# A change to a kernel

A Trainium2 kernel in raw Bass. Each change is traced through the code before it is run; then its result is given, and at the end why.

## The inputs

From the reference program:

~~~python
kernel_name = 'mk_xattn_ffn_d4_seqx_r8_f9d2dc'
~~~

The reference program's inputs, by name, type and shape:

~~~text
x: float32 [16, 128, 256]
ctx_2048: float32 [16, 128, 256]
fside_S2_0: float32 [128]
mask_SxS2_bc0: bool [128, 128]
mask_BxS2_bk0: bool [16, 128]
L0_xattn_Wq: float32 [256, 256]
L0_xattn_bq: float32 [256]
L0_xattn_Wk: float32 [64, 256]
L0_xattn_bk: float32 [64]
L0_xattn_Wv: float32 [64, 256]
L0_xattn_bv: float32 [64]
L0_xattn_Wo: float32 [256, 256]
L0_xattn_bo: float32 [256]
L0_ffn_w_gate: float32 [1024, 256]
L0_ffn_w_up: float32 [1024, 256]
L0_ffn_w_down: float32 [256, 1024]
L1_xattn_k: float32 [16, 256]
L1_ffn_w_norm: float32 [256]
L1_ffn_w_router: float32 [256, 32]
L1_ffn_w_gate: float32 [32, 256, 176]
L1_ffn_w_up: float32 [32, 256, 176]
L1_ffn_w_down: float32 [32, 176, 256]
L1_ffn_sw_gate: float32 [256, 704]
L1_ffn_sw_up: float32 [256, 704]
L1_ffn_sw_down: float32 [704, 256]
L1_ffn_w_shared_gate: float32 [256, 1]
L2_xattn_Wq: float32 [256, 256]
L2_xattn_Wk: float32 [64, 256]
L2_xattn_Wv: float32 [64, 256]
L2_xattn_Wfc: float32 [256, 256]
L2_xattn_bfc: float32 [256]
L2_ffn_Wr: float32 [16, 256]
L2_ffn_bias: float32 [16]
L2_ffn_Wg: float32 [16, 256, 128]
L2_ffn_Wu: float32 [16, 256, 128]
L2_ffn_Wd: float32 [16, 128, 256]
L2_ffn_sWg: float32 [256, 128]
L2_ffn_sWu: float32 [256, 128]
L2_ffn_sWd: float32 [128, 256]
L3_ffn_gate_kernel: float32 [256, 8]
L3_ffn_wi_0: float32 [8, 256, 256]
L3_ffn_wi_1: float32 [8, 256, 256]
L3_ffn_wo: float32 [8, 256, 256]
~~~

## The kernel

This version passes the check below. Parts that the changes do not touch are left out, as marked.

~~~python
import itertools
from contextlib import ExitStack, contextmanager
import numpy as np
import concourse.bass as bass
from concourse import mybir
P = 128
B = 16
T = B * P
D = 256
KC = D // P
H, HD = 32, 8
G = 8
# ... lines 13 to 63 left out
def after(t, n):
    return not isinstance(t, int) or t >= n
def ahead(t, n, total=B):
    return not isinstance(t, int) or t + n < total
EPS_Q = float(np.float32(1e-5))
FF = 1024
NF = FF // P
# ... lines 71 to 78 left out
class Core:
    def __init__(self, nc, ctx, dram):
# ... lines 81 to 108 left out
        self.ffn_raw = [self.sb(f"ffn_raw{n}", [P, KC * FF], F32, self.early) for n in range(3)]
        self.had = self.sb("had_matrix", [P, P], F32, self.early)
        self.w_int = [self.sb(f"w_int{n}", [P, KC * FF], BF16, self.early) for n in range(3)]
        self.w_sum = self.sb("w_sum", [P, 6], F32, self.early)
        self.w_all = self.sb("w_all", [P, P, 6], F32, self.early)
        self.w_mean, self.w_scale = (self.sb(n, [P, 3], F32, self.early) for n in ("w_mean", "w_scale"))
# ... lines 115 to 128 left out
    def sb(self, name, shape, dt=F32, ctx=None):
        return (ctx or self.ctx).enter_context(self.nc.sbuf_tensor(name, shape, dt))
# ... lines 131 to 166 left out
def normalise(dve, core, out, b):
    return dve.tensor_scalar(out, core.xt(b), core.stats[:, bass.ds(b, 1), 0], core.rstd[:, bass.ds(b, 1)],
                             ALU.subtract, ALU.mult)
# ... lines 170 to 173 left out
def load_inputs(core):
    nc, dram = core.nc, core.dram
    with core.stage() as st:
# ... lines 177 to 202 left out
        def _(act):
            act.wait_ge(s["kv_put"], 1)
            act.activation(a["kvT0"][:, :], ps_kv[:, 0:P], ACT.Identity, bias=a["bias_kv"][:, :]).then_inc(s["kv_done"], 1)
# ... lines 206 to 237 left out
def load_ahead(core, sp, b):
    if b < 3:
        for half in range(2):
            sp.dma_start(core.ffn_raw[b][:, half * FF:half * FF + FF],
                         core.dram[("l0f_wg", "l0f_wu", "l0f_wd")[b]][:, half * FF:half * FF + FF]).then_inc(core.ffn_in[b], 16)
# ... lines 243 to 251 left out
def hold_experts(core, name, ctx):
    E, FE = EXPERTS[name]
    FCH = min(FE, P)
    core.experts[name] = (core.sb(f"{name}_w_gu_all", [P, E * KC * 2 * FE], F32, ctx),
                          core.sb(f"{name}_w_d_all", [FCH, E * (FE // FCH) * D], F32, ctx))
def load_experts(core, sp, name):
    w_gu_all, w_d_all = core.experts[name]
    E = EXPERTS[name][0]
# ... lines 260 to 263 left out
def gqa_attention(core, name, w, masked):
    nc, dram = core.nc, core.dram
    with core.stage() as st:
        held_sb, held_sem = (core.first_sb, core.first_sem) if masked else (core.second_sb, core.second_sem)
        def sb(n, shape, dt=F32):
            if n in held_sb:
                return held_sb[n]
            return core.sb(f"{name}_{n}", shape, dt, st)
# ... lines 272 to 284 left out
        xn = sb("xn", [P, D])
# ... lines 286 to 302 left out
        (w_in, const_done, mask_done, xn_done, xnT_put, xnT_done, q_put, q_done, kv_put, kv_done, k_out,
         k_spread, v_put, v_done, s_put, max_done, exp_done, t_put, t_done_v, t_done_a, pv_put, o_done, r_put, attn_done,
         a_put, a_done, y_put, y_read, rstd_done) = (sem(n) for n in (
             "w_in", "const_done", "mask_done", "xn_done", "xnT_put", "xnT_done", "q_put", "q_done",
# ... lines 307 to 330 left out
        def _(sp):
# ... lines 332 to 345 left out
            def turn(b, u):
                keep_k(b, u)
                if ahead(b, 2):
# ... lines 349 to 377 left out
        def _(pool):
# ... lines 379 to 382 left out
            for u in range(2):
                pool.memset(v_aug[u][:, :], 0.0).then_inc(const_done, 1)
            pool.wait_ge(const_done, 2)
            for u in range(2):
                pool.memset(v_places(u)[:, :, :, HD], 1.0).then_inc(const_done, 1)
# ... lines 388 to 399 left out
            def quantise(step):
# ... lines 401 to 405 left out
                if part == 0:
                    pool.tensor_scalar(raw, raw, core.w_scale[:, n:n + 1], MAGIC, ALU.mult, ALU.add)
                elif part == 1:
                    pool.tensor_scalar(raw, raw, MAGIC + 1.0, MAGIC - 1.0, ALU.min, ALU.max)
                else:
                    pool.tensor_scalar(core.w_int[n][:, :], raw, -MAGIC, 1.0, ALU.add, ALU.mult)
# ... lines 412 to 424 left out
        def _(dve):
            def sum_weights(n, half):
                dve.wait_ge(core.ffn_in[n], 16 * (half + 1))
                dve.tensor_reduce(core.w_sum[:, 2 * n + half:2 * n + half + 1], core.ffn_raw[n][:, half * FF:half * FF + FF],
                                  AX.X, ALU.add, apply_absolute_value=True).then_inc(sum_done, 1)
            def mean_weights():
                dve.wait_ge(core.sums_in, 16)
                dve.tensor_reduce(core.w_mean[:, :], core.w_all[:, :, :].rearrange("p q (n h) -> p n q h", h=2), AX.XY, ALU.add)
            def scale_weights():
                dve.drain()
                dve.tensor_scalar(core.w_mean[:, :], core.w_mean[:, :], 1.0 / (D * FF), 1e-5, ALU.mult, ALU.max)
                dve.drain()
                dve.reciprocal(core.w_scale[:, :], core.w_mean[:, :]).then_inc(scale_done, 1)
            def xn_of(b):
# ... lines 439 to 441 left out
                normalise(dve, core, xn[:, :], b).then_inc(xn_done, 1)
# ... lines 443 to 454 left out
            def weigh(b, u):
                dve.wait_ge(r_put, b + 1)
                o = ps_o[:, :].rearrange("p (h e) -> p h e", h=H)
                dve.reciprocal(recip[:, :], o[:, :, HD])
# ... lines 459 to 481 left out
            def batch(b, u):
                if ahead(b, 2):
# ... lines 484 to 549 left out
        def _(act):
            def copy_xnT(b):
# ... lines 552 to 556 left out
                act.activation(xnT[:, :, :].rearrange("p c t -> p (c t)"), ps_io[:, 0:D], ACT.Copy)\
                    .then_inc(xnT_done, 1)
            def copy_kv(b, u):
# ... lines 560 to 563 left out
                if masked:
                    act.activation(kvT[u][:, :], ps_io[:, D:D + P], ACT.Identity, bias=bias_kv[:, :]).then_inc(kv_done, 1)
                else:
                    act.activation(kvT[u][:, :], ps_io[:, D:D + P], ACT.Copy).then_inc(kv_done, 1)
            def copy_q(b, u):
# ... lines 569 to 571 left out
                for c in range(KC):
                    src = ps_io[:, D + c * P:D + c * P + P]
                    if masked:
                        act.activation(qT[u][:, c, :], src, ACT.Identity, bias=bias_q[:, c:c + 1]).then_inc(q_done, 1)
                    else:
                        act.activation(qT[u][:, c, :], src, ACT.Copy).then_inc(q_done, 1)
            def copy_v(b, u):
# ... lines 579 to 581 left out
                act.activation(v_places(u)[:, :, :, 0:HD],
                               ps_io[:, 0:G * HD].rearrange("p (c j d) -> p c j d", c=KC, j=4), ACT.Copy).then_inc(v_done, 1)
            def exps(b, c):
                for j in range(4):
# ... lines 586 to 589 left out
                    for r in range(R):
                        last = act.activation(prob[4 * c + j][:, r * P:r * P + P], ps_s[j][:, r * P:r * P + P], ACT.Exp,
                                              bias=neg_max[:, j, r:r + 1])
                    last.then_inc(exp_done, 1)
            def copy_probT(b, c, j):
# ... lines 595 to 599 left out
                act.activation(probT[4 * c + j][:, :], ps_t[j % 2][:, :], ACT.Copy).then_inc(t_done_a, 1)
            def copy_o(b):
# ... lines 602 to 604 left out
                act.activation(o_sb[:, :], ps_o[:, :], ACT.Copy).then_inc(o_done, 1)
            def batch(b, u):
                exps(b, 0)
                if ahead(b, 1):
# ... lines 609 to 615 left out
                if ahead(b, 2):
# ... lines 617 to 620 left out
            act.wait_ge(const_done, 4)
# ... lines 622 to 631 left out
        def _(pe):
            def turn_xn(b):
# ... lines 634 to 642 left out
                for c in range(KC):
                    last = pe.transpose(ps_io[:, c * P:c * P + P], xn[:, c * P:c * P + P], core.ident[:, :])
# ... lines 645 to 710 left out
            def turn_attn(b, u):
                pe.wait_ge(attn_done, b + 1)
                if ahead(b, 2):
# ... lines 714 to 727 left out
            def batch(b, u):
# ... lines 729 to 738 left out
                if ahead(b, 1):
# ... lines 740 to 753 left out
                if ahead(b, 1):
                    masks(b + 1, 0, 1 - u, 0)
                if ahead(b, 2):
# ... lines 757 to 759 left out
                if ahead(b, 1):
# ... lines 761 to 763 left out
                if ahead(b, 1):
# ... lines 765 to 767 left out
                if ahead(b, 1):
# ... lines 769 to 792 left out
def channel_attention(core, name):
    nc, dram = core.nc, core.dram
    CH, CD = 8, 16
    with core.stage() as st:
        def sb(n, shape, dt=F32):
            return core.sb(f"{name}_{n}", shape, dt, st)
# ... lines 799 to 802 left out
        xn, shift = [sb(f"xn{u}", [P, D]) for u in range(2)], sb("shift", [P, B])
# ... lines 804 to 819 left out
        (const_done, combined, var_done, q_spread, v_done, s_put, max_done, exp_done, t_put, t_done_v, t_done_a, pv_put, o_done,
         r_put, attn_done, a_put, x_done) = (sem(n) for n in (
             "const_done", "combined", "var_done", "q_spread", "v_done", "s_put", "max_done", "exp_done", "t_put",
# ... lines 823 to 843 left out
        def _(pool):
            for u in range(2):
                pool.memset(v_aug[u][:, :, :, :], 0.0).then_inc(const_done, 1)
            pool.wait_ge(const_done, 2)
            for u in range(2):
                pool.memset(v_aug[u][:, :, :, CD], 1.0).then_inc(const_done, 1)
            pool.memset(eps_pair[:, 0:1], 0.0).then_inc(const_done, 1)
            pool.memset(eps_pair[:, 1:2], LN_EPS).then_inc(const_done, 1)
# ... lines 852 to 876 left out
            def spread(b, u):
                if b >= READY:
                    find_rstd(b, b + 1)
                pool.tensor_scalar(xn[u][:, :], core.xt(b), core.rstd[:, b:b + 1], shift[:, b:b + 1], ALU.mult, ALU.add)
# ... lines 881 to 883 left out
                pool.tensor_tensor(q_head[u][:, :, :], xn[u][:, :].unsqueeze(1).broadcast_to([P, 2, D]),
# ... lines 885 to 900 left out
        def _(dve):
# ... lines 902 to 918 left out
            def weigh(b, u, c):
                dve.wait_ge(r_put, b * 2 + c + 1)
                o = ps_o[:, :].rearrange("p (m h e) -> p m h e", m=2, h=4)
                dve.reciprocal(recip[:, :, :], o[:, :, :, CD])
# ... lines 923 to 948 left out
            def batch(b, u):
                look = after(b, READY - 2) and ahead(b, 2)
# ... lines 951 to 962 left out
            dve.wait_ge(const_done, 6)
# ... lines 964 to 976 left out
        def _(act):
            def values(b, u):
# ... lines 979 to 981 left out
                act.activation(v_aug[u][:, :, :, 0:CD], ctxT[u][:, :, :].rearrange("p c (h d) -> p c h d", h=CH),
                               ACT.Copy).then_inc(v_done, 1)
            def exps(b, c, j):
# ... lines 985 to 988 left out
                for m in range(2):
                    last = act.activation(prob[4 * c + j][:, m * D:m * D + D], ps_s[j][:, m * D:m * D + D], ACT.Exp,
                                          bias=neg_max[:, j, m:m + 1])
                last.then_inc(exp_done, 1)
            def copy_probT(b, c, j):
# ... lines 994 to 996 left out
                act.activation(probT[4 * c + j][:, :], ps_t[j % 2][:, :], ACT.Copy).then_inc(t_done_a, 1)
            def copy_o(b, c):
# ... lines 999 to 1001 left out
                act.activation(o_sb[c][:, :], ps_o[:, :], ACT.Copy).then_inc(o_done, 1)
            def batch(b, u):
                for c in range(2):
# ... lines 1005 to 1015 left out
                    if c == 1 and ahead(b, 1):
                        values(b + 1, 1 - u)
            act.wait_ge(const_done, 6)
# ... lines 1019 to 1033 left out
                        if m == 0 and (c or after(b, 1)):
                            pe.wait_ge(exp_done, b * CH + 4 * c + j - 3)
                        mm = pe.matmul(ps_s[j][:, m * D:m * D + D], q_head[u][rows, c, m * P:m * P + P], ctx[u][rows, :],
                                       start=True, stop=True)
                        if m:
                            mm.then_inc(s_put, 1)
            def turn_prob(b, c, j):
                n = b * CH + 4 * c + j
                pe.wait_ge(exp_done, n + 1)
                if c or j >= 2 or after(b, 1):
                    pe.wait_ge((t_done_a, t_done_v)[j % 2], b * 4 + 2 * c + j // 2)
                for m in range(2):
                    for k in range(2):
                        last = pe.transpose(ps_t[j % 2][:, k * D + m * P:k * D + m * P + P],
                                            prob[4 * c + j][:, m * D + k * P:m * D + k * P + P], core.ident[:, :])
                last.then_inc(t_put, 1)
            def weigh_values(b, c, u):
                pe.wait_ge(t_done_a, b * 4 + 2 * c + 2)
                pe.wait_ge(t_done_v, b * 4 + 2 * c + 2)
                if c == 0:
                    pe.wait_ge(v_done, b + 1)
                if c or after(b, 1):
                    pe.wait_ge(attn_done, b * 2 + c)
                for k in range(2):
                    for j in range(4):
                        last = pe.matmul(ps_o[32 * j:32 * j + 32, :], v_aug[u][:, k, 2 * j + c, :],
                                         probT[4 * c + j][:, k * D:k * D + D], start=(k == 0), stop=(k == 1))
                last.then_inc(pv_put, 1)
            def turn_o(b, c):
                pe.wait_ge(o_done, b * 2 + c + 1)
                for m in range(2):
                    last = pe.transpose(ps_o[:, m * P:m * P + P], o_sb[c][:, m * P:m * P + P], core.ident[:, :])
                last.then_inc(r_put, 1)
            def turn_attn(b, u):
                pe.wait_ge(attn_done, b * 2 + 2)
                if after(b, 1):
                    pe.wait_ge(x_done, b)
                for m in range(2):
                    last = pe.transpose(ps_out[:, m * P:m * P + P], attn[u][:, m, :], core.ident[:, :])
                last.then_inc(a_put, 1)
            def batch(b, u):
                scores(b, 0, u)
                if after(b, 2):
                    turn_o(b - 2, 1)
                if after(b, 1):
                    turn_prob(b - 1, 1, 0)
                    turn_prob(b - 1, 1, 1)
                    weigh_values(b - 1, 0, 1 - u)
                    turn_prob(b - 1, 1, 2)
                    turn_prob(b - 1, 1, 3)
                if after(b, 2):
                    turn_attn(b - 2, u)
                scores(b, 1, u)
                if after(b, 1):
                    turn_o(b - 1, 0)
                turn_prob(b, 0, 0)
                turn_prob(b, 0, 1)
                if after(b, 1):
                    weigh_values(b - 1, 1, 1 - u)
                turn_prob(b, 0, 2)
                turn_prob(b, 0, 3)
            over_tiles(pe, batch)
            turn_o(B - 2, 1)
            for j in range(4):
                turn_prob(B - 1, 1, j)
            weigh_values(B - 1, 0, 1)
            turn_attn(B - 2, 0)
            turn_o(B - 1, 0)
            weigh_values(B - 1, 1, 1)
            turn_o(B - 1, 1)
            turn_attn(B - 1, 1)
MAGIC = 1.5 * 2.0 ** 23
def hadamard_ffn(core, name):
    nc, dram = core.nc, core.dram
    with core.stage() as st:
        def sb(n, shape, dt=F32):
            return core.sb(f"{name}_{n}", shape, dt, st)
        def sem(n):
            return core.sem(f"{name}_{n}", st)
        wq, w_mean = core.w_int, core.w_mean
# ... lines 1114 to 1126 stand in the diff
        gate = sb("gate", [P, FF])
        prod = [sb(f"prod{u}", [P, FF]) for u in range(2)]
# ... lines 1129 to 1135 stand in the diff
        ps_u = core.ps(f"{name}_ps_u", [P, FF], F32, st)
        ps_t = core.ps(f"{name}_ps_t", [P, W4], F32, st)
        ps_q = core.ps(f"{name}_ps_q", [P, W4], F32, st)
        ps_f = core.ps(f"{name}_ps_f", [P, FF], F32, st)
        ps_hqT = ps_q[:, 0:D].bitcast(BF16)
        ps_xqT = ps_q[:, 0:P].bitcast(BF16)
        ps_y = ps_q[:, D:2 * D]
        (const_done, xq_done, deq_done, xqT_put, xqT_done, gate_put,
         up_put, silu_done, prod_done, mixed_done, mixT_put, mixT_done, had_put, b_scale, round_done, hq_done,
         hqT_put, hqT_done, y_put, x_done) = (sem(n) for n in (
             "const_done", "xq_done", "deq_done", "xqT_put",
             "xqT_done", "gate_put", "up_put", "silu_done", "prod_done", "mixed_done", "mixT_put", "mixT_done",
             "had_put", "b_scale", "round_done", "hq_done", "hqT_put", "hqT_done", "y_put", "x_done"))
        rstd_done, shift_done, normed, x_scaled, x_rounded = (sem(n) for n in (
            "rstd_done", "shift_done", "normed", "x_scaled", "x_rounded"))
        zeroed = sem("zeroed")
        block = st.enter_context(nc.Block())
        @block.sync
        def _(sp):
            sp.wait_ge(zeroed, 1)
            sp.dma_start(core.results[:, :].rearrange("(n p) d -> p n d", p=P),
                         core.zeros[:, :].unsqueeze(1).broadcast_to([P, 4 * B + 1, D])).then_inc(core.cleared, 16)
        @block.gpsimd
# ... lines 1159 to 1165 stand in the diff
                    pool.wait_ge(mixT_put, t - 1)
                for n, (src, dst) in enumerate(((prod[u], fly), (fly, prod[u]), (prod[u], mixed[u]))):
                    v, o = (m[:, :].rearrange("p (a two c) -> p a two c", two=2, c=P << n) for m in (src, dst))
                    if n:
                        pool.drain()
                    pool.tensor_tensor(o[:, :, 0, :], v[:, :, 0, :], v[:, :, 1, :], ALU.add)
                    last = pool.tensor_tensor(o[:, :, 1, :], v[:, :, 0, :], v[:, :, 1, :], ALU.subtract)
                last.then_inc(mixed_done, 1)
            over_tiles(pool, butterflies)
        @block.vector
        def _(dve):
            def shifts(lo, hi):
                dve.scalar_tensor_tensor(out=shift[:, lo:hi], in0=core.stats[:, lo:hi, 0], scalar=-1.0, in1=core.rstd[:, lo:hi],
                                         op0=ALU.mult, op1=ALU.mult).then_inc(shift_done, 1)
            def measure_x(t, u):
                dve.wait_ge(normed, t + 1)
                dve.tensor_reduce(a_max[u][:, :], xn[u][:, :], AX.X, ALU.max, apply_absolute_value=True)
# ... lines 1183 to 1196 stand in the diff
                if after(t, 2):
                    dve.wait_ge(mixed_done, t - 1)
                dve.scalar_tensor_tensor(out=prod[u][:, :], in0=ps_u[:, :], scalar=deq[u][:, 1:2], in1=gate[:, :],
                                         op0=ALU.mult, op1=ALU.mult).then_inc(prod_done, 1)
            def scale_h(t, u):
                dve.wait_ge(had_put, t + 1)
                dve.tensor_reduce(b_max[:, :], ps_f[:, :], AX.X, ALU.max, apply_absolute_value=True)
                dve.drain()
                dve.tensor_scalar(b_max[:, :], b_max[:, :], 32 * EPS_Q, 1.0 / 128, ALU.max, ALU.mult)
                dve.drain()
                dve.tensor_scalar(b_deq[u][:, :], b_max[:, :], w_mean[:, 2:3], 1.0 / 32, ALU.mult, ALU.mult)
                dve.reciprocal(b_rec[:, :], b_max[:, :]).then_inc(b_scale, 1)
            def quantise_h(t):
# ... lines 1210 to 1216 stand in the diff
                                         op0=ALU.mult, op1=ALU.add).then_inc(x_done, 1)
# ... lines 1218 to 1225 stand in the diff
                if ahead(t, 4):
                    measure_x(t + 4, u)
                if after(t, 1):
                    add_to_x(t - 1, 1 - u)
                quantise_h(t)
# ... lines 1231 to 1244 stand in the diff
            finish_rows(dve, core, 0, B - 1)
            add_to_x(B - 1, 1)
            finish_rows(dve, core, B - 1, B)
        @block.scalar
        def _(act):
            def norm(t, u):
                act.activation(xn[u][:, :], core.xt(t), ACT.Identity, bias=shift[:, bass.ds(t, 1)],
                               scale=core.rstd[:, bass.ds(t, 1)]).then_inc(normed, 1)
            def round_x(t, u):
# ... lines 1254 to 1269 stand in the diff
            def copy_mixedT(t, half):
                act.wait_ge(mixT_put, 2 * t + half + 1)
                if after(t, 1) and half == 0:
                    act.wait_ge(had_put, t)
# ... lines 1274 to 1282 stand in the diff
                if after(t, 1) and half == 0:
                    act.wait_ge(y_put, t)
                act.activation(hqT[:, half * W4:half * W4 + W4], ps_hqT, ACT.Copy).then_inc(hqT_done, 1)
            def tile(t, u):
                copy_mixedT(t, 0)
                copy_mixedT(t, 1)
                if ahead(t, 2):
                    silu(t + 2, u)
                if after(t, 1):
                    copy_hqT(t - 1, 0)
                    copy_hqT(t - 1, 1)
                if ahead(t, 3):
                    copy_xqT(t + 3, 1 - u)
                round_h(t)
                if ahead(t, 4):
# ... lines 1298 to 1320 stand in the diff
        @block.tensor
        def _(pe):
            def turn_xq(t, u):
                pe.wait_ge(xq_done, t + 1)
                if after(t, 1):
                    pe.wait_ge(xqT_done, t)
                if after(t, 4):
                    pe.wait_ge(hqT_done, 2 * t - 6)
                for c in range(KC):
                    last = pe.transpose(ps_xqT[:, c * P:c * P + P], xq[:, c * P:c * P + P], core.identb[:, :])
                last.then_inc(xqT_put, 1)
            def gate_up(t, u, which):
                if which == 0:
                    pe.wait_ge(xqT_done, t + 1)
                for ps, w, free, put in ((ps_g, gate_w, silu_done, gate_put), (ps_u, up_w, prod_done, up_put))[which:which + 1]:
                    if after(t, 1):
                        pe.wait_ge(free, t)
                    for h in range(2):
                        for c in range(KC):
                            last = pe.matmul(ps[:, h * W4:h * W4 + W4], xqT[u][:, c, :], w[:, c, h * W4:h * W4 + W4],
                                             start=(c == 0), stop=(c == KC - 1))
                    last.then_inc(put, 1)
            def turn_mixed(t, u, half):
                if half == 0:
                    pe.wait_ge(mixed_done, t + 1)
                if half or after(t, 1):
                    pe.wait_ge(mixT_done, 2 * t + half)
                for c in range(half * NF // 2, (half + 1) * NF // 2):
                    at = (c % (NF // 2)) * P
                    last = pe.transpose(ps_t[:, at:at + P], mixed[u][:, c * P:c * P + P], core.ident[:, :])
                last.then_inc(mixT_put, 1)
            def transform(t, half):
# ... lines 1353 to 1359 stand in the diff
                    last.then_inc(had_put, 1)
            def turn_hq(t, half):
                if half == 0:
                    pe.wait_ge(hq_done, t + 1)
                    if after(t, 1):
                        pe.wait_ge(x_done, t)
                    if ahead(t, 3):
                        pe.wait_ge(xqT_done, t + 4)
                else:
                    pe.wait_ge(hqT_done, 2 * t + 1)
                for c in range(NF // 2):
                    at = half * W4 + c * P
                    last = pe.transpose(ps_hqT[:, c * P:c * P + P], hq[:, at:at + P], core.identb[:, :])
                last.then_inc(hqT_put, 1)
            def down(t):
                pe.wait_ge(hqT_done, 2 * t + 2)
                if ahead(t, 4):
                    pe.wait_ge(xqT_done, t + 5)
                for c in range(NF):
                    last = pe.matmul(ps_y, hqT[:, c * P:c * P + P], down_w[:, c, :], start=(c == 0), stop=(c == NF - 1))
                last.then_inc(y_put, 1)
            def tile(t, u):
                for half in range(2):
                    turn_mixed(t, u, half)
                    if ahead(t, 2):
                        gate_up(t + 2, u, half)
                for half in range(2):
                    transform(t, half)
                    if after(t, 1):
                        turn_hq(t - 1, half)
                if ahead(t, 3):
                    turn_xq(t + 3, 1 - u)
                if after(t, 1):
                    down(t - 1)
            pe.wait_ge(core.had_in, 16)
            turn_xq(0, 0)
            turn_xq(1, 1)
            gate_up(0, 0, 0)
            gate_up(0, 0, 1)
            turn_xq(2, 0)
            gate_up(1, 1, 0)
            gate_up(1, 1, 1)
            over_long_pipe(pe, tile)
            turn_hq(B - 1, 0)
            turn_hq(B - 1, 1)
            down(B - 1)
def gated_long_conv(core, name):
    nc, dram = core.nc, core.dram
    NH, N8 = 16, 8
    COLS = B * N8 * N8
    with core.stage() as st:
        def sb(n, shape, dt=F32, c=st):
            return core.sb(f"{name}_{n}", shape, dt, c)
        def sem(n):
            return core.sem(f"{name}_{n}", st)
        ctxT, taps = core.ctxT, core.taps
        vT = sb("vT", [P, KC, B, P])
        outT = sb("outT", [P, KC, B, P])
        (xn_done, xnT_put, xnT_done, kv_done, tap_done, y_put, z_done, fold_done, gated, sum_put, skipped,
         out_put, x_done) = (sem(n) for n in (
             "xn_done", "xnT_put", "xnT_done", "kv_done", "tap_done", "y_put", "z_done", "fold_done",
             "gated", "sum_put", "skipped", "out_put", "x_done"))
        ctx_in = [sem(f"ctx_in{r}") for r in range(RING)]
        rstd_done, shift_done, weighed = (sem(n) for n in ("rstd_done", "shift_done", "weighed"))
        with ExitStack() as ph:
            xn = [sb(f"xn{u}", [P, D], F32, ph) for u in range(2)]
            ctx = [sb(f"ctx{r}", [P, D], F32, ph) for r in range(RING)]
            part = [sb(f"part{u}", [P, D], F32, ph) for u in range(2)]
            skip_row = [sb(f"skip_row{u}", [P, D], F32, ph) for u in range(2)]
            shift = sb("shift", [P, B], F32, ph)
            ps = [core.ps(f"{name}_ps_x{u}", [P, W4], F32, ph) for u in range(2)]
            ps_sum = [core.ps(f"{name}_ps_sum{u}", [P, W4], F32, ph) for u in range(2)]
            block = ph.enter_context(nc.Block())
            @block.sync
            def _(sp):
                def load(b, r):
                    if after(b, RING):
                        sp.wait_ge(weighed, b - (RING - 1))
                    sp.dma_start(ctx[r][:, :], dram["ctx"][bass.ds(b, 1)].rearrange("a p d -> p (a d)"))\
                      .then_inc(ctx_in[r], 16)
# ... lines 1440 to 1448 left out
            def _(dve):
# ... lines 1450 to 1455 left out
                def gate(b, r):
# ... lines 1457 to 1461 left out
                    dve.scalar_tensor_tensor(out=part[u][:, :], in0=xn[u][:, :], scalar=core.skip[:, :],
# ... lines 1463 to 1470 left out
                def tile(b, r):
                    if ahead(b, 1):
# ... lines 1473 to 1479 left out
            def _(act):
                def norm(b):
# ... lines 1482 to 1485 left out
                    act.activation(xn[u][:, :], core.xt(b), ACT.Identity, bias=shift[:, b:b + 1],
                                   scale=core.rstd[:, b:b + 1]).then_inc(xn_done, 1)
                def copy_xnT(b):
                    act.wait_ge(xnT_put, b + 1)
                    act.activation(vT[:, :, b, :], ps[b % 2][:, 0:D].rearrange("p (c t) -> p c t", c=KC), ACT.Copy)\
# ... lines 1491 to 1501 left out
            def _(pe):
                def turn(b, u):
# ... lines 1504 to 1506 left out
                    for c in range(KC):
                        last = pe.transpose(ps[u][:, c * P:c * P + P], xn[u][:, c * P:c * P + P], core.ident[:, :])
# ... lines 1509 to 1519 left out
        with ExitStack() as ph:
# ... lines 1521 to 1538 left out
            def _(act):
                act.wait_ge(core.conv_in, 16 * (KC + 3))
                def stage(h, u):
                    if after(h, 2):
                        act.wait_ge(y_put, h * 2 - 2)
                    act.activation(tap[u][:, :], taps[:, bass.ds(h, 1), :].rearrange("p a l -> p (a l)"), ACT.Copy)\
# ... lines 1545 to 1601 left out
def moe_ffn(core, name, E, K, FE, capacity=None, shared=0, rms=False, biased=False, renorm=False, top_softmax=False,
# ... lines 1603 to 1613 left out
    with core.stage() as st:
        def sb(n, shape, dt=F32):
            return core.sb(f"{name}_{n}", shape, dt, st)
# ... lines 1617 to 1630 left out
        before, onesb = sb("before", [P, P], BF16), sb("onesb", [P, P], BF16)
# ... lines 1632 to 1667 left out
        if biased:
            bias = sb("bias", [P, E])
        if rms:
            norm_w = sb("norm_w", [P, D])
            xn, rms_f = [sb(f"xn{u}", [P, D]) for u in range(RING)], sb("rms_f", [P, B])
# ... lines 1673 to 1686 left out
        (w_in, sw_in, const_done, row_done, xT_put, xT_done,
         l_put, l_done, max_done, e_done, chosen_done, place_put, counted, owner_done, tile_marked, row_scaled, pair_marked, time_marked, row_marked, tokens_put, tokens_done, from_done, to_done, gate_e,
         sg_put, s_silu, s_early_mul, s_mul, sd_put, sd_done, in_turned, in_copied, gu_put, e_silu, e_mul, h_turned,
         h_copied, yd_put, y_copied, added) = (sem(n) for n in (
             "w_in", "sw_in", "const_done", "row_done",
# ... lines 1692 to 1733 left out
        def _(sp):
            sp.dma_start(router[:, :, :], dram[f"{name}_router"]).then_inc(w_in, 16)
            if biased:
                sp.dma_start(bias[:, :], dram[f"{name}_bias"].partition_broadcast(P)).then_inc(w_in, 16)
# ... lines 1738 to 1797 left out
        def _(pool):
# ... lines 1799 to 1813 left out
            pool.iota(expert[:, :], [[1, E]], base=0, channel_multiplier=0, allow_small_or_imprecise_dtypes=True)\
                .then_inc(const_done, 1)
            pool.memset(before[:, :], 1.0).then_inc(const_done, 1)
            pool.memset(onesb[:, :], 1.0).then_inc(const_done, 1)
            pool.wait_ge(const_done, 3)
            pool.affine_select(out=before[:, :], in_=before[:, :], compare_op=ALU.is_gt, fill=0.0, base=0,
                               pattern=[[1, P]], channel_multiplier=-1).then_inc(const_done, 1)
            for out, pattern, rowwise in ((tile_no, [[1, NT]], 0), (lane, [[1, P]], 0), (row_of, [[0, 1]], 1)):
                pool.iota(out[:, :], pattern, base=0, channel_multiplier=rowwise,
                          allow_small_or_imprecise_dtypes=True).then_inc(const_done, 1)
            if not capacity:
                pool.memset(ones_e[:, :], 1.0).then_inc(const_done, 1)
# ... lines 1826 to 1871 left out
        def _(dve):
# ... lines 1873 to 1880 left out
            def row(t):
                if rms:
                    dve.wait_ge(normed, t + 1)
                    dve.scalar_tensor_tensor(out=row_of_tile(t), in0=xn[t % RING][:, :], scalar=rms_f[:, t:t + 1],
# ... lines 1885 to 1887 left out
            def keep_logits(t):
                dve.wait_ge(l_put, t + 1)
                if biased:
                    dve.tensor_tensor(logit[:, t, :], ps_r[t % 2][:, 0:NL], bias[:, :], ALU.add).then_inc(l_done, 1)
# ... lines 1892 to 1918 left out
            dve.wait_ge(const_done, n_const)
# ... lines 1920 to 1932 left out
            if not top_softmax:
                dve.tensor_tensor(prob[:, :, :], logit[:, :, 0:E], best.broadcast_to([P, B, E]), ALU.subtract)
            dve.tensor_tensor(weight[:, :, :], top[:, :, 0:K], best.broadcast_to([P, B, K]), ALU.subtract)\
# ... lines 1936 to 1939 left out
            else:
# ... lines 1941 to 1943 left out
                dve.tensor_scalar(tiles[:, :], tiles[:, :], 1.0 / 256 - 0.5, MAGIC, ALU.add, ALU.add)
                dve.drain()
                dve.tensor_scalar(tiles[:, :], tiles[:, :], MAGIC, None, ALU.subtract)
# ... lines 1947 to 1949 left out
                dve.tensor_tensor(base[:, :], ends[:, :], tiles[:, :], ALU.subtract)
# ... lines 1951 to 1974 left out
            dve.tensor_scalar(slot_tile[:, :, :], slot_tile[:, :, :], MAGIC, MAGIC, ALU.add, ALU.subtract)
# ... lines 1976 to 2023 left out
            dve.reciprocal(red[:, :], red[:, :])
# ... lines 2025 to 2031 left out
            if renorm:
# ... lines 2033 to 2037 left out
                dve.reciprocal(red[:, :], red[:, :])
                dve.drain()
                dve.tensor_tensor(weight[:, :, :], weight[:, :, :], red[:, :].unsqueeze(2).broadcast_to([P, B, K]), ALU.mult)
            if rms:
# ... lines 2042 to 2044 left out
                dve.reciprocal(gate_f[:, :], gate_f[:, :])
# ... lines 2046 to 2069 left out
            def expert_tile(j, r):
                if ahead(j, 1, NT):
# ... lines 2072 to 2129 left out
        def _(act):
            def norm(t):
                if t >= RING:
                    act.wait_ge(row_done, t - (RING - 1))
                act.activation(xn[t % RING][:, :], core.xt(t), ACT.Identity, bias=shift[:, t:t + 1],
                               scale=core.rstd[:, t:t + 1]).then_inc(normed, 1)
            def copy_xT(t):
# ... lines 2137 to 2139 left out
                act.activation(xT[:, :, x_cols(t)], ps_x[t % 2][:, :].rearrange("p (c t) -> p c t", c=KC),
                               ACT.Copy).then_inc(xT_done, 1)
            def early_step(n):
# ... lines 2143 to 2147 left out
                act.activation(s_up[n % 2][0:m, :], ps_u[n % 2][0:m, :], ACT.Copy).then_inc(s_silu, 1)
            def rescale(t):
                act.activation(core.xt(t), core.xt(t), ACT.Identity, bias=shift[:, t:t + 1],
                               scale=grow[:, t:t + 1]).then_inc(rescaled, 1)
# ... lines 2152 to 2167 left out
            if rms:
                act.activation(gate_f[:, :], logit[:, :, E], ACT.Exp, scale=-1.0).then_inc(gate_e, 1)
# ... lines 2170 to 2180 left out
            with nc.allow_low_precision(reason="whole numbers under 256"):
                if push:
                    for k in range(K):
                        last = act.activation(in_tile[:, 2, k::K, :], marks[:, k::K, :], ACT.Copy, scale=float(k + 1))
                    last.then_inc(pair_marked, 1)
                for t in range(B):
                    act.activation(in_tile[:, 1, t * K:t * K + K, :], marks[:, t * K:t * K + K, :], ACT.Copy,
                                   scale=float(t)).then_inc(time_marked, 1)
# ... lines 2189 to 2192 left out
            def copy_in(j, u):
# ... lines 2194 to 2196 left out
                act.activation(xinT[u][:, :, :].rearrange("p c t -> p (c t)"), ps_x[u][:, :], ACT.Copy)\
# ... lines 2198 to 2203 left out
            def copy_h(j, u):
# ... lines 2205 to 2207 left out
                act.activation(hT_sb[u][:, :, :].rearrange("p c t -> p (c t)"), ps_u[u][0:FCH, 0:NJ * P], ACT.Copy)\
                    .then_inc(h_copied, 1)
            def expert_tile(j, r):
                if ahead(j, 2, NT):
                    copy_in(j + 2, r % 2)
                if ahead(j, 1, NT):
# ... lines 2214 to 2228 left out
        def _(pe):
# ... lines 2230 to 2286 left out
            pe.wait_ge(const_done, n_const)
# ... lines 2288 to 2360 left out
            def expert_tile(j, r):
                if ahead(j, 2, NT):
                    turn_in(j + 2, (r + 2) % XR)
                if ahead(j, 1, NT):
# ... lines 2365 to 2403 left out
    core.second_sb = {n: core.sb(f"l2a_{n}", shape, F32, ctx) for n, shape in (
        ("wq", [P, KC, D]), ("wkv", [P, KC, P]), ("ctxT0", [P, KC, P]))}
    core.second_sem = {n: ctx.enter_context(core.nc.semaphore(f"l2a_{n}")) for n in ("w_in", "ctx_in0")}
# ... lines 2407 to 2413 left out
    core.carried = {"got": core.sb("l2f_got", [P, RING * K * D], F32, ctx),
                    "weight": core.sb("l2f_weight", [P, B, K], F32, ctx),
                    "from_slot": core.sb("l2f_from_slot", [P, B, K], U32, ctx)}
def build(nc, dram, out, stages):
    with ExitStack() as ctx:
        core = Core(nc, ctx, dram)
        core.out = out
# ... lines 2421 to 2499 left out
~~~

## The check

Each version is built for the chip and then run in the instruction-level simulator with its race detector on. The run must end, and the outputs must be finite and agree with the reference within bounds. A version can fail by a data race, a semaphore race, a deadlock, NaN or inf, wrong values, a read of memory that it has not written, or a refusal by the build. The simulator fills memory that was never written with NaN and refuses most reads of bytes that still belong to an earlier tile. The race detector takes semaphore waits and drains, with what follows from them, as order. Queue order serves between TensorE's matmuls and transposes, except in the row-tile case below; on another engine it does not order a compute instruction's write after an earlier compute instruction's read, whatever the distance. It also counts as data races, when nothing orders them, two engines on one PSUM bank and 32-partition quadrant, reads included; two matmuls from different row tiles of one tiling mode into one bank and quadrant; and two Pool instructions in which different Q7 cores both read or both write the same 16 partitions, the cores being counted from each operand's start partition. A wait on an engine's compute instruction covers its earlier compute instructions. Most reads of SBUF or PSUM bytes last written under another tensor's name are refused, padding included.

## Change 1, to the kernel above

~~~diff
--- before.py
+++ after.py
@@ -1114,13 +1114,13 @@
         gate_w, up_w = (wq[n][:, :].rearrange("p (c f) -> p c f", c=KC) for n in range(2))
         down_w = wq[2][:, :].rearrange("p (c f) -> p c f", c=NF)
         had = core.had
-        magic = sb("magic", [P, 1])
+        magic, clip_at, top_level = (sb(n, [P, 1]) for n in ("magic", "clip_at", "top_level"))
         xn = [sb(f"xn{u}", [P, D]) for u in range(2)]
         xr = sb("xr", [P, D])
         shift = sb("shift", [P, B])
         xq = sb("xq", [P, D], BF16)
         xqT = [sb(f"xqT{u}", [P, KC, P], BF16) for u in range(2)]
-        a_max, a_rec = [sb(f"a_max{u}", [P, 1]) for u in range(2)], sb("a_rec", [P, 1])
+        a_max, a_rec = ([sb(f"{n}{u}", [P, 1]) for u in range(2)] for n in ("a_max", "a_rec"))
         deq = [sb(f"deq{u}", [P, 2]) for u in range(2)]
         b_max, b_rec = sb("b_max", [P, 1]), sb("b_rec", [P, 1])
         b_deq = [sb(f"b_deq{u}", [P, 1]) for u in range(2)]
@@ -1129,7 +1129,6 @@
         fly = sb("fly", [P, FF])
         mixed = [sb(f"mixed{u}", [P, FF]) for u in range(2)]
         mixedT = sb("mixedT", [P, FF])
-        rounded = sb("rounded", [P, FF])
         hq = sb("hq", [P, FF], BF16)
         hqT = sb("hqT", [P, FF], BF16)
         ps_g = core.ps(f"{name}_ps_g", [P, FF], F32, st)
@@ -1159,7 +1158,8 @@
         def _(pool):
             rstd_in_parts(pool, core, rstd_done)
             pool.memset(core.zeros[:, :], 0.0).then_inc(zeroed, 1)
-            pool.memset(magic[:, :], MAGIC).then_inc(const_done, 1)
+            for n, value in ((magic, MAGIC), (clip_at, MAGIC + 127.0), (top_level, 127.0)):
+                pool.memset(n[:, :], value).then_inc(const_done, 1)
             def butterflies(t, u):
                 pool.wait_ge(prod_done, t + 1)
                 if after(t, 2):
@@ -1183,14 +1183,12 @@
                 dve.drain()
                 dve.tensor_scalar(a_max[u][:, :], a_max[u][:, :], 1e-5, 1.0 / 128, ALU.max, ALU.mult)
                 dve.drain()
-                dve.reciprocal(a_rec[:, :], a_max[u][:, :]).then_inc(x_scaled, 1)
-                dve.tensor_scalar(deq[u][:, :], w_mean[:, 0:2], a_max[u][:, :], None, ALU.mult)\
-                   .then_inc(deq_done, 1)
-            def clip_x(t):
-                dve.wait_ge(x_rounded, t + 1)
-                if after(t, 1):
-                    dve.wait_ge(xqT_put, t)
-                dve.tensor_scalar(xq[:, :], xr[:, :], MAGIC, 127.0, ALU.subtract, ALU.min).then_inc(xq_done, 1)
+                if after(t, 2):
+                    dve.wait_ge(x_rounded, t - 1)
+                dve.reciprocal(a_rec[u][:, :], a_max[u][:, :]).then_inc(x_scaled, 1)
+                for n in range(2):
+                    dve.tensor_scalar(deq[u][:, n:n + 1], w_mean[:, n:n + 1], a_max[u][:, :], None, ALU.mult)\
+                       .then_inc(deq_done, 1)
             def gate_times_up(t, u):
                 dve.wait_ge(silu_done, t + 1)
                 dve.wait_ge(up_put, t + 1)
@@ -1210,7 +1208,7 @@
                 dve.wait_ge(round_done, t + 1)
                 if after(t, 1):
                     dve.wait_ge(hqT_put, 2 * t)
-                dve.tensor_scalar(hq[:, :], rounded[:, :], MAGIC, 127.0, ALU.subtract, ALU.min).then_inc(hq_done, 1)
+                dve.tensor_scalar(hq[:, :], ps_f[:, :], MAGIC, 127.0, ALU.subtract, ALU.min).then_inc(hq_done, 1)
             def add_to_x(t, u):
                 dve.wait_ge(y_put, t + 1)
                 dve.scalar_tensor_tensor(out=core.xt(t), in0=ps_y, scalar=b_deq[u][:, :], in1=core.xt(t),
@@ -1218,8 +1216,6 @@
                 dve.drain()
                 row_stats(dve, core, t)
             def tile(t, u):
-                if ahead(t, 3):
-                    clip_x(t + 3)
                 if ahead(t, 2):
                     gate_times_up(t + 2, u)
                 scale_h(t, u)
@@ -1231,14 +1227,11 @@
             dve.wait_ge(rstd_done, 1)
             shifts(0, FIRST)
             measure_x(0, 0)
-            clip_x(0)
             dve.wait_ge(rstd_done, 2)
             shifts(FIRST, B)
             measure_x(1, 1)
-            clip_x(1)
             gate_times_up(0, 0)
             measure_x(2, 0)
-            clip_x(2)
             gate_times_up(1, 1)
             measure_x(3, 1)
             over_x_pipe(dve, tile)
@@ -1254,16 +1247,22 @@
                 act.wait_ge(x_scaled, t + 1)
                 if after(t, 1):
                     act.wait_ge(xq_done, t)
-                act.activation(xr[:, :], xn[u][:, :], ACT.Identity, bias=magic[:, :], scale=a_rec[:, :])\
+                act.activation(xr[:, :], xn[u][:, :], ACT.Identity, bias=magic[:, :], scale=a_rec[u][:, :])\
                     .then_inc(x_rounded, 1)
+            def clip_x(t):
+                act.wait_ge(x_rounded, t + 1)
+                if after(t, 1):
+                    act.wait_ge(xqT_put, t)
+                act.activation(xq[:, :], xr[:, :], ACT.Relu, bias=clip_at[:, :], scale=-1.0).then_inc(xq_done, 1)
             def copy_xqT(t, u):
                 act.wait_ge(xqT_put, t + 1)
                 if after(t, 2):
                     act.wait_ge(up_put, t - 1)
-                act.activation(xqT[u][:, :, :].rearrange("p c t -> p (c t)"), ps_xqT, ACT.Copy).then_inc(xqT_done, 1)
+                act.activation(xqT[u][:, :, :].rearrange("p c t -> p (c t)"), ps_xqT, ACT.Identity, bias=top_level[:, :],
+                               scale=-1.0).then_inc(xqT_done, 1)
             def silu(t, u):
                 act.wait_ge(gate_put, t + 1)
-                act.wait_ge(deq_done, t + 1)
+                act.wait_ge(deq_done, 2 * t + 2)
                 if after(t, 1):
                     act.wait_ge(prod_done, t)
                 act.activation(gate[:, :], ps_g[:, :], ACT.Silu, scale=deq[u][:, 0:1]).then_inc(silu_done, 1)
@@ -1274,9 +1273,7 @@
                 act.activation(mixedT[:, half * W4:half * W4 + W4], ps_t[:, :], ACT.Copy).then_inc(mixT_done, 1)
             def round_h(t):
                 act.wait_ge(b_scale, t + 1)
-                if after(t, 1):
-                    act.wait_ge(hq_done, t)
-                act.activation(rounded[:, :], ps_f[:, :], ACT.Identity, bias=magic[:, :], scale=b_rec[:, :])\
+                act.activation(ps_f[:, :], ps_f[:, :], ACT.Identity, bias=magic[:, :], scale=b_rec[:, :])\
                     .then_inc(round_done, 1)
             def copy_hqT(t, half):
                 act.wait_ge(hqT_put, 2 * t + half + 1)
@@ -1298,23 +1295,29 @@
                     round_x(t + 4, u)
                 if ahead(t, 5):
                     norm(t + 5, 1 - u)
+                if ahead(t, 4):
+                    clip_x(t + 4)
             act.wait_ge(shift_done, 1)
             norm(0, 0)
             norm(1, 1)
-            act.wait_ge(const_done, 1)
+            act.wait_ge(const_done, 3)
             round_x(0, 0)
+            clip_x(0)
             round_x(1, 1)
             copy_xqT(0, 0)
+            clip_x(1)
             norm(2, 0)
             copy_xqT(1, 1)
             silu(0, 0)
             round_x(2, 0)
+            clip_x(2)
             act.wait_ge(shift_done, 2)
             norm(3, 1)
             copy_xqT(2, 0)
             silu(1, 1)
             round_x(3, 1)
             norm(4, 0)
+            clip_x(3)
             over_x_pipe(act, tile)
             copy_hqT(B - 1, 0)
             copy_hqT(B - 1, 1)
@@ -1353,7 +1356,7 @@
                 if half == 0:
                     pe.wait_ge(mixT_done, 2 * t + 2)
                     if after(t, 1):
-                        pe.wait_ge(round_done, t)
+                        pe.wait_ge(hq_done, t)
                 for c in range(half * NF // 2, (half + 1) * NF // 2):
                     last = pe.matmul(ps_f[:, c * P:c * P + P], mixedT[:, c * P:c * P + P], had[:, :], start=True, stop=True)
                 if half:
~~~

### Trace

1. Hunks in order.
 - Allocation: `clip_at` and `top_level` join `magic` as [P,1]; `a_rec` becomes two buffers; `rounded` [P,FF] goes.
 - Pool: three memsets, each incrementing `const_done`.
 - DVE `measure_x`: new wait on `x_rounded`, `a_rec[u]`, `deq` written as two columns with two `deq_done` increments. DVE `clip_x` goes, with its waits on `x_rounded` and `xqT_put`.
 - DVE `quantise_h` reads `ps_f` in place of `rounded`.
 - DVE tile and prologue lose `clip_x`.
 - ACT: `round_x` uses `a_rec[u]`; a new `clip_x` uses Relu; `copy_xqT` uses Identity with `top_level`; `silu` waits for 2t+2; `round_h` writes `ps_f` in place and loses its `hq_done` wait; tile and prologue gain `clip_x`.
 - PE `transform`: waits `hq_done` instead of `round_done`.

2. Constants. Pool writes all three, each with an increment, and ACT does `act.wait_ge(const_done, 3)` before the first `round_x`. The first reads of `clip_at` and `top_level` come after that. Only Pool increments `const_done`, three times in total. Closed.

3. Values of the clip. Does the Relu form give the same numbers? `xr` = MAGIC + q, with q about -128..128. MAGIC is 1.5·2^23, where fp32 spacing is 1, so MAGIC+127 is exact. Relu(-xr + MAGIC + 127) = max(127 - q, 0) = 127 - min(q,127), which lies in 0..255. These are integers of at most 8 bits, exact in bf16. A transpose writes its input dtype uncast, by the Trainium skill's PSUM page. `copy_xqT` then yields 127 - (127 - min(q,127)) = min(q,127), exact in bf16. The old code clipped only at the top as well, so the value is equal.

4. Operands. The Trainium skill's ScalarE page gives func(scale·in + bias) with [128,1] pointers, and says relu, copy and identity appear in every set. `ps_xqT` is a bf16 read of PSUM, allowed at element alignment. `round_h` writes fp32 to PSUM, a 4-byte dtype. `quantise_h` takes one PSUM tensor input and writes bf16 to SBUF. All legal. The 1024-column `ps_f` crosses two banks, but only a matmul is tied to one bank.

5. `xr` and `xq` on ACT. `clip_x(t)` waits `x_rounded` t+1, so its read of `xr` follows `round_x(t)` by a semaphore, not by queue order. `round_x(t)` waits `xq_done` t, so the rewrite of `xr` follows `clip_x(t-1)`. `clip_x(t)` waits `xqT_put` t, so PE has read `xq` for t-1. PE `turn_xq(t)` waits `xq_done` t+1. Closed.

6. `xn`, now that the DVE clip is gone. `norm` has no wait of its own in the printed lines; is its write ordered after the earlier reads? `norm(2,0)` rewrites `xn[0]`, read by `round_x(0)`: ACT passed `x_rounded` 1 in `clip_x(0)`. `norm(3,1)`: `clip_x(1)` waited 2. `norm(4,0)`: `clip_x(2)` waited 3. In tile t, `norm(t+5,1-u)` rewrites the buffer of `round_x(t+3)`; `clip_x(t+3)` in tile t-1 (or the prologue) waited t+4. `measure_x` reads are covered because `round_x` waits `x_scaled`, which follows the reduce and its drain. Closed.

7. `a_rec[u]`. `measure_x(t)` overwrites what `round_x(t-2)` read, and waits `x_rounded` t-1, the count after `round_x(t-2)`. First case t=2: waits 1, `round_x(0)`. In tile 0, `measure_x(4)` waits 3, `round_x(2)`, from the prologue. Closed.

8. `deq` and `a_max`. Two increments per tile make 2t+2 after tile t, matching `silu`; both come from DVE. `gate_times_up(t)` reads column 1 after `silu_done` t+1, which follows deq 2t+2, so the same-engine read is ordered. Rewrites: `measure_x(t+4,u)` follows `gate_times_up(t+2,u)` with drains of `scale_h` and `measure_x` between; ACT's column 0 read is behind `silu_done`. `a_max[u]` is rewritten two measures later, with drains between. In the prologue `measure_x(1)` drains before `measure_x(2)`. Closed.

9. `ps_f` in place. PE writes, `had_put` t+1, DVE reduce, drains, `b_scale` t+1, ACT `round_h(t)` reads and writes, `round_done` t+1, DVE `quantise_h(t)` reads, `hq_done` t+1, PE `transform(t+1,0)` waits `hq_done` t+1. Every handover of those banks passes through a semaphore, so no two engines meet there. Half 1 follows in PE order, after the same wait. Matmuls use `start=True`, so the values ACT left are overwritten. `b_rec` is rewritten by `scale_h(t+1)` after DVE waited `round_done` t+1. The dropped `hq_done` wait protected `rounded`, which no longer exists.

10. The bank of `ps_q`, shared by xqT, hqT and y. `turn_xq(t+3)` waits `hqT_done` 2t; `turn_hq(t-1,0)` before it waits `x_done` t-1, so DVE's `add_to_x(t-2)` read is past. `down(t-1)` waits `xqT_done` t+4, so `copy_xqT(t+3)` is past. `turn_hq(t-1,0)` waits `xqT_done` t+3. The new `copy_xqT` is the same read with the same semaphores. DVE no longer waits on `xqT_put`, but its accesses here are only `ps_y`, behind `y_put`. Closed.

11. Prologue deadlock. ACT: `round_x(0)`, `clip_x(0)`, `round_x(1)`; `copy_xqT(0)` needs `turn_xq(0)`, released by `clip_x(0)`. `clip_x(1)` needs `xqT_put` 1, already met. `copy_xqT(1)` needs `turn_xq(1)`: `xq_done` 2 and `xqT_done` 1, met. `silu(0)` needs gate 1 and deq 2. `round_x(2)` needs `measure_x(2)`, behind `gate_times_up(0)`, which needs `silu_done` 1, and `norm(2)`, already issued. `clip_x(2)` needs `xqT_put` 2. `copy_xqT(2)` needs `xq_done` 3 and `up_put` 1. `round_x(3)` needs `measure_x(3)`: `normed` 4, `silu_done` 2, `x_rounded` 2, all earlier. `clip_x(3)` needs `xqT_put` 3, passed. It drains.

12. Middle trip t=5. ACT ends with `round_x(9)`, `norm(10)`, `clip_x(9)`, which needs `xqT_put` 9, already met by `copy_xqT(8)`. PE `turn_xq(8)` needs `xq_done` 9, from `clip_x(8)` in tile 4. PE `transform(5,0)` needs `hq_done` 5, from `quantise_h(4)`: it needs `round_done` 5, `hqT_put` 8 from PE tile 4, and, queued before it, `add_to_x(3)`, needing `y_put` 4 from `down(3)` at the end of PE tile 4. None depends on PE tile 5. DVE `measure_x(9)` needs `normed` 10, from `norm(9)` in tile 4, and `x_rounded` 8. No cycle.

13. Last trips. At t=12, `ahead(t,4)` is false, so round, measure and clip stop together at 15; `turn_xq(15)` is in tile 12, after `clip_x(15)` in tile 11. `transform(15)` waits `hq_done` 15. The body of `over_x_pipe` is left out; the new guard is the same `ahead(t,4)` that `round_x` uses.

14. Forecast. No fault was found. The riskiest new access is `round_h` rewriting `ps_f` in place, then read by DVE while PE wants the banks; `pe.wait_ge(hq_done, t)` closes it. Next is `norm` rewriting `xn`, closed by `act.wait_ge(x_rounded, t + 1)` in `clip_x`. The version should pass.

Verdict before the run: it passes the check (chance of passing: 92 in 100).

### Result

The version passed the check. It also gave the right result on a Trainium2 chip.

## Why change 1 passed

A near version failed with a data race:

~~~text
RaceCondition: Single-core race (core 0)
WRITE(l0f_a_rec) without proper synchronization with prior op READ(l0f_a_rec) which is Activation instruction #611, but this WRITE is only synchronized with Activation instructions through #610.
Prior Instruction I-3258 : ACT Activation wait:S[l0f_x_scaled]>=1 out=[dt.float32@l0f_xr_set:[[256, 128], [1, 256]]] in=[dt.float32@l0f_xn0_set:[[256, 128], [1, 256]], dt.float32@l0f_magic_set:[[1, 128], [1, 1]], dt.float32@l0f_a_rec_set:[[1, 128], [1, 1]], 0] func=ActivationFunctionType.Identity  update:S[l0f_x_rounded]++1
[cut]
~~~

From that version to this one:

~~~diff
--- before.py
+++ after.py
@@ -1121,5 +1121,5 @@
         xq = sb("xq", [P, D], BF16)
         xqT = [sb(f"xqT{u}", [P, KC, P], BF16) for u in range(2)]
-        a_max, a_rec = [sb(f"a_max{u}", [P, 1]) for u in range(2)], sb("a_rec", [P, 1])
+        a_max, a_rec = ([sb(f"{n}{u}", [P, 1]) for u in range(2)] for n in ("a_max", "a_rec"))
         deq = [sb(f"deq{u}", [P, 2]) for u in range(2)]
         b_max, b_rec = sb("b_max", [P, 1]), sb("b_rec", [P, 1])
@@ -1184,5 +1184,7 @@
                 dve.tensor_scalar(a_max[u][:, :], a_max[u][:, :], 1e-5, 1.0 / 128, ALU.max, ALU.mult)
                 dve.drain()
-                dve.reciprocal(a_rec[:, :], a_max[u][:, :]).then_inc(x_scaled, 1)
+                if after(t, 2):
+                    dve.wait_ge(x_rounded, t - 1)
+                dve.reciprocal(a_rec[u][:, :], a_max[u][:, :]).then_inc(x_scaled, 1)
                 for n in range(2):
                     dve.tensor_scalar(deq[u][:, n:n + 1], w_mean[:, n:n + 1], a_max[u][:, :], None, ALU.mult)\
@@ -1244,5 +1246,7 @@
             def round_x(t, u):
                 act.wait_ge(x_scaled, t + 1)
-                act.activation(xr[:, :], xn[u][:, :], ACT.Identity, bias=magic[:, :], scale=a_rec[:, :])\
+                if after(t, 1):
+                    act.wait_ge(xq_done, t)
+                act.activation(xr[:, :], xn[u][:, :], ACT.Identity, bias=magic[:, :], scale=a_rec[u][:, :])\
                     .then_inc(x_rounded, 1)
             def clip_x(t):
~~~

`a_rec` is where the change could most easily have broken. Before it, DVE `clip_x(t)` waited `x_rounded` t+1 ahead of `measure_x(t+1)`, so the single `a_rec` was free before the next reciprocal. Moving `clip_x` to ACT removes that wait.

The near version kept one `a_rec` with no replacement wait. Its message names a write of `l0f_a_rec` against the read by I-3258, which waits `l0f_x_scaled` >= 1 and reads `l0f_xn0`. That is `round_x(0)`. The write is likely the reciprocal of `measure_x(1)`; the message does not name it.

Here `a_rec` has two buffers and `dve.wait_ge(x_rounded, t - 1)` stands before the reciprocal. `measure_x(1)` writes `a_rec1`, while `measure_x(2)` waits for 1, the count `round_x(0)` reaches. Tile 0's `measure_x(4)` waits for 3, set by `round_x(2)` in the prologue, so no cycle forms.

The third hunk also adds `act.wait_ge(xq_done, t)`, keeping `round_x(t)` from overwriting `xr` under `clip_x(t-1)`. The message does not cover this; that line's removal alone is not run.

The deciding rule comes from the check and the message: a write needs a wait that covers the earlier read on another engine.

The trace in hindsight. Step 7 decided it: the wait for t-1 equals the count after `round_x(t-2)`, first 1 at t=2 and 3 for `measure_x(4)`. Step 5 closed the other line the near version lacked, the `xq_done` wait.

Step 14 ranked `ps_f` and `xn` as riskiest; the near run broke at `a_rec`, which step 7 had already closed. Step 13 rests partly on `over_x_pipe`, whose body is left out.

The simulator pass settles the in-place `ps_f` handover and the prologue order for the checker; the chip run gave the right result.

To carry over. When a consumer moves from one engine to another, list the waits that leave with it and check which other buffers, such as a small per-row scale, those waits also protected from being overwritten.
